# A change to a kernel

A Trainium2 kernel in Tile for eight cores. Each change is traced through the code before it is run; then its result is given, and at the end why.

## The inputs

From the reference program:

~~~python
kernel_name = 'mk_perceiver_d1_seqx_r2_49ff15'
~~~

The reference program's inputs, by name, type and shape, before any split over the cores:

~~~text
x: bfloat16 [1, 512, 512]
ctx_768: bfloat16 [1, 8192, 384]
L0_xattn_Wq: bfloat16 [512, 1024]
L0_xattn_Wk: bfloat16 [384, 1024]
L0_xattn_Wv: bfloat16 [384, 1024]
L0_xattn_Wo: bfloat16 [1024, 512]
L0_xattn_bo: bfloat16 [512]
L0_attn_Wq: bfloat16 [512, 512]
L0_attn_Wk: bfloat16 [512, 512]
L0_attn_Wv: bfloat16 [512, 512]
L0_attn_Wo: bfloat16 [512, 512]
L0_ffn_router_w: bfloat16 [512, 8]
L0_ffn_w_in: bfloat16 [8, 512, 512]
L0_ffn_b_in: bfloat16 [8, 512]
L0_ffn_w_out: bfloat16 [8, 512, 512]
L0_ffn_b_out: bfloat16 [8, 512]
~~~

## The kernel

This version passes the check below.

~~~python
import math
import ml_dtypes
import numpy as np
import concourse.bass as bass
import concourse.tile as tile
from concourse import mybir
BF = mybir.dt.bfloat16
F32 = mybir.dt.float32
ACT = mybir.ActivationFunctionType
ALU = mybir.AluOpType
GROUPS = [list(range(8))]
NC = 8
EPS = 1e-5
BIG = 3.0e38
RLO, RHI = 2.0**-100, 2.0**60
def input_shard_spec():
    ax = ("core_a", "core_b", "hbm")
    return {
        "x": (None, ax, None),
        "ctx_768": (None, ax, None),
        "L0_attn_Wq": (ax, None),
        "L0_attn_Wk": (ax, None),
        "L0_attn_Wv": (ax, None),
        "L0_attn_Wo": (ax, None),
    }
def _tables():
    bf = ml_dtypes.bfloat16
    cst = np.zeros((128, 272), np.float32)
    cst[:, 0:128] = np.eye(128)
    for r in range(8):
        for xx in range(16):
            cst[16 * r + xx, 128 + xx] = 1.0
    cst[:, 144:272] = 1.0
    inv = (1.0 / 10000.0 ** (np.arange(0, 32, 2, dtype=np.float32) / np.float32(32))).astype(np.float32)
    pos = np.arange(512, dtype=np.float32)
    fr = np.outer(pos, inv).astype(np.float32)
    cos, sin = np.cos(fr), np.sin(fr)
    rope = np.zeros((8, 128, 4, 64), np.float32)
    sc = -1.0 / math.sqrt(32.0)
    for d in range(128):
        j = d % 32
        f = j % 16
        sg = -1.0 if j < 16 else 1.0
        for r in range(8):
            p = slice(64 * r, 64 * r + 64)
            rope[r, d, 0] = cos[p, f]
            rope[r, d, 1] = sg * sin[p, f]
            rope[r, d, 2] = cos[p, f] * sc
            rope[r, d, 3] = sg * sin[p, f] * sc
    mask = np.zeros((8, 128, 4, 8, 16), np.float32)
    t, r, xx = np.meshgrid(np.arange(4), np.arange(8), np.arange(16), indexing="ij")
    tok = 64 * r + 16 * t + xx
    for c in range(8):
        for i in range(128):
            mask[c, i] = np.where(tok > 64 * c + i % 64, BIG, 0.0)
    return cst.astype(bf), rope.reshape(8, 128, 256), mask.reshape(8, 128, 512).astype(bf)
class Kernel:
    slow = False
    def __init__(self, tc, ins, outs, tabs):
        self.tc, self.nc, self.ins, self.outs, self.tabs = tc, tc.nc, ins, outs, tabs
    def load(self):
        nc, sp, ins = self.nc, self.sp, self.ins
        cst_d, rope_d, mask_d = self.tabs
        S, A = nc.sync, nc.scalar
        pid = nc.sync.partition_id()
        self.junk = sp.tile([128, 512], BF, name="junk")
        nc.vector.memset(self.junk[:], 0.0)
        self.x0 = sp.tile([64, 512], BF, name="x0")
        S.dma_start(out=self.x0[:], in_=ins["x"][0])
        self.cst = sp.tile([128, 272], BF, name="cst")
        A.dma_start(out=self.cst[:], in_=cst_d[:, :])
        self.ctx = [sp.tile([128, 4, 384], BF, tag=("kall", "cx1")[i], name=f"ctx{i}") for i in range(2)]
        cv = ins["ctx_768"][0].rearrange("(k p) c -> p k c", p=128)
        wqv = ins["L0_xattn_Wq"][:, :].rearrange("(c p) n -> p c n", p=128)
        wkv = ins["L0_xattn_Wk"][:, :].rearrange("(c p) n -> p c n", p=128)
        wvv = ins["L0_xattn_Wv"][:, :].rearrange("(c p) n -> p c n", p=128)
        self.wq = sp.tile([128, 4, 1024], BF, tag="wq", name="wq")
        self.wk = [sp.tile([128, 3, n], BF, name=f"wk{n}") for n in (256, 768)]
        self.wv = [sp.tile([128, 3, n], BF, name=f"wv{n}") for n in (256, 768)]
        A.dma_start(out=self.wq[:, :, 0:512], in_=wqv[:, :, 0:512])
        S.dma_start(out=self.ctx[0][:], in_=cv[:, 0:4, :])
        A.dma_start(out=self.wk[0][:], in_=wkv[:, :, 0:256])
        S.dma_start(out=self.ctx[1][:], in_=cv[:, 4:8, :])
        A.dma_start(out=self.wv[0][:], in_=wvv[:, :, 0:256])
        self.aw = sp.tile([128, 2, 512], BF, name="aw")
        self.bo = sp.tile([64, 512], BF, name="bo")
        self.rope = sp.tile([128, 4, 64], F32, name="rope")
        self.mask = sp.tile([128, 512], BF, name="mask")
        self.wrb = sp.tile([128, 4, 8], BF, name="wrb")
        self.bin = sp.tile([128, 512], BF, name="bin")
        nc.gpsimd.memset(self.bin[:], 0.0)
        self.bout = sp.tile([128, 512], BF, name="bout")
        nc.gpsimd.memset(self.bout[:], 0.0)
        self.late = []
        self.late.append((self.wk[1][:], wkv[:, :, 256:1024]))
        self.late.append((self.wv[1][:], wvv[:, :, 256:1024]))
        for k, n in enumerate(("Wq", "Wk", "Wv", "Wo")):
            self.late.append((self.aw[64 * (k % 2) : 64 * (k % 2) + 64, k // 2, :], ins[f"L0_attn_{n}"][:, :]))
        self.late.append((self.wq[:, :, 512:1024], wqv[:, :, 512:1024]))
        self.late.append((self.bo[:], ins["L0_xattn_bo"][:].unsqueeze(0).to_broadcast([64, 512])))
        self.late.append((self.rope[:].rearrange("p a b -> p (a b)"), rope_d[bass.ds(pid, 1), :, :].rearrange("o p f -> (o p) f")))
        self.late.append((self.mask[:], mask_d[bass.ds(pid, 1), :, :].rearrange("o p f -> (o p) f")))
        self.late.append((self.wrb[:], ins["L0_ffn_router_w"][:, :].rearrange("(c p) n -> p c n", p=128)))
        self.late.append((self.bin[0:8, :], ins["L0_ffn_b_in"][:, :]))
        self.late.append((self.bout[0:8, :], ins["L0_ffn_b_out"][:, :]))
        self.wo = sp.tile([128, 8, 512], BF, name="wo")
        self.win = [sp.tile([128, 4, 512], BF, name=f"win{e}") for e in range(8)]
        self.wout = [sp.tile([128, 4, 512], BF, name=f"wout{e}") for e in range(6)]
        wov = ins["L0_xattn_Wo"][:, :].rearrange("(c p) n -> p c n", p=128)
        self.bulk = [(self.wo[:, 0:4, :], wov[:, 0:4, :]), (self.wo[:, 4:8, :], wov[:, 4:8, :])]
        self.bulk += [(self.win[e][:], ins["L0_ffn_w_in"][e].rearrange("(c p) n -> p c n", p=128)) for e in range(8)]
        self.bulk += [(self.wout[e][:], ins["L0_ffn_w_out"][e].rearrange("(c p) n -> p c n", p=128)) for e in range(6)]
        self.ident = self.cst[:, 0:128]
        self.sel = self.cst[:, 128:144]
        self.mhalf = sp.tile([128, 1], F32, name="mhalf")
        nc.gpsimd.memset(self.mhalf[:], -0.5)
        self.id32 = sp.tile([64, 64], F32, name="id32")
        nc.gpsimd.tensor_copy(self.id32[:], self.cst[0:64, 0:64])
        self.wr = sp.tile([128, 4, 8], F32, name="wr")
    def late_weights(self):
        w = self.sp.tile([128, 2, 4, 512], BF, tag="wq", name="wout67")
        for e in (6, 7):
            self.wout.append(w[:, e - 6])
            self.bulk.append((w[:, e - 6], self.ins["L0_ffn_w_out"][e].rearrange("(c p) n -> p c n", p=128)))
    def load_late(self, behind):
        for k, (dst, src) in enumerate(self.late):
            d = self.nc.sync.dma_start(out=dst, in_=src)
            self.after(d, behind)
    def load_bulk(self, behind):
        if not self.bulk:
            return
        dst, src = self.bulk.pop(0)
        d = self.nc.sync.dma_start(out=dst, in_=src)
        self.after(d, behind)
    def after(self, late, early):
        if self.slow:
            return
        self.tc.add_manual_dep(late.ins, early.ins.name, mybir.DependencyInfo(mybir.DependencyClass.Sync, mybir.DependencyReason.DATA), reason="paced load")
    def wcol(self, w, c, j):
        return w[0][:, c, 128 * j : 128 * j + 128] if j < 2 else w[1][:, c, 128 * j - 256 : 128 * j - 128]
    def kvbank(self, dt=F32):
        return self.pp.tile([128, 512 if dt is F32 else 1024], dt, tag="kv", name="kvb", bufs=1)
    def sbank(self):
        return self.ps.tile([128, 2, 512], F32, tag="s", name="sb", bufs=3)
    def obank(self):
        return self.pp.tile([128, 512], F32, tag="o", name="ob", bufs=1)
    def bank(self):
        return self.ps.tile([128, 512], F32, tag="b", name="bk", bufs=6)
    def warm(self, n, d):
        for _ in range(n):
            self.nc.tensor.matmul(d, lhsT=self.junk[:, 0:128], rhs=self.junk[:], start=True, stop=True)
    def layernorm(self, src, tag, fp32=False, sb=None, fill=0):
        nc, sp = self.nc, self.sp
        st = sp.tile([64, 6], F32, name=f"st{tag}")
        nc.vector.bn_stats(out=st[:], in_=src)
        mv = sp.tile([64, 2], F32, name=f"mv{tag}")
        nc.vector.bn_aggr(out=mv[:], in_=st[:])
        ve = sp.tile([64, 1], F32, name=f"ve{tag}")
        nc.vector.tensor_scalar(ve[:], mv[:, 1:2], EPS, None, ALU.add)
        rs = sp.tile([64, 1], F32, name=f"rs{tag}")
        nc.gpsimd.tensor_tensor(rs[:], ve[:], self.mhalf[0:64, :], op=ALU.pow)
        dt = F32 if fp32 else BF
        xn = sp.tile([64, 512], dt, tag="xf" if fp32 else "xn", name=f"xn{tag}")
        nc.vector.tensor_scalar(xn[:], src if sb is None else sb, mv[:, 0:1], rs[:], ALU.subtract, ALU.mult)
        if fill:
            self.warm(fill, self.obank()[:])
        ps = self.obank()[:] if fp32 else self.obank()[:].bitcast(BF)
        ident = self.id32[:] if fp32 else self.ident[0:64, 0:64]
        for c in range(4):
            nc.tensor.transpose(ps[:, 64 * c : 64 * c + 64], xn[:, 128 * c : 128 * c + 128], ident)
        xt = sp.tile([128, 4, 64], BF, name=f"xt{tag}")
        nc.vector.tensor_copy(xt[:].rearrange("p c t -> p (c t)"), ps[:, 0:256])
        if not fp32:
            return xt
        x32 = sp.tile([128, 4, 64], F32, name=f"x32{tag}")
        nc.scalar.copy(x32[:].rearrange("p c t -> p (c t)"), ps[:, 0:256])
        return xt, x32
    def front(self):
        nc, sp = self.nc, self.sp
        self.qm = [sp.tile([128, 256], BF, name=f"qm{h}") for h in range(2)]
        self.qall = [sp.tile([128, 8, 256], BF, tag=f"qall{h}", name=f"qall{h}") for h in range(2)]
        self.xta = self.layernorm(self.x0[:], "a", fill=10)
    def proj_q(self, h, cc):
        nc = self.nc
        ps = self.kvbank()
        for d in range(4):
            for c in range(4):
                nc.tensor.matmul(ps[:, 64 * d : 64 * d + 64], lhsT=self.wq[:, c, 512 * h + 128 * d : 512 * h + 128 * d + 128], rhs=self.xta[:, c, :], start=c == 0, stop=c == 3)
        nc.vector.tensor_copy(self.qm[h][:], ps[:, 0:256])
        inc = cc.remote_dma_broadcast_einops(self.qall[h][:], self.qm[h][:], remote_sem=cc.sems[10 + h], repeat="R p f -> S p R f")
        cc.wait_inc(cc.sems[10 + h], inc, acquire=[self.qall[h][:]])
    def ctx_transpose(self, i):
        nc, sp = self.nc, self.sp
        self.ctxT[i] = sp.tile([128, 3, 512], BF, name=f"ctxT{i}")
        for c in range(3):
            ps = self.sbank()[:].rearrange("p a n -> p (a n)").bitcast(BF)
            for k in range(4):
                nc.tensor.transpose(ps[:, 128 * k : 128 * k + 128], self.ctx[i][:, k, 128 * c : 128 * c + 128], self.ident)
            if c % 2 == 0:
                nc.vector.tensor_copy(self.ctxT[i][:, c, :], ps[:, 0:512])
            else:
                nc.scalar.copy(self.ctxT[i][:, c, :], ps[:, 0:512])
    def weights_exchange(self, cc):
        nc, sp = self.nc, self.sp
        wt = sp.tile([128, 2, 4, 128], BF, name="wtl")
        ps = self.kvbank(BF)
        for g in range(2):
            for c in range(4):
                o = (4 * g + c) * 128
                nc.tensor.transpose(ps[:, o : o + 128], self.aw[:, g, 128 * c : 128 * c + 128], self.ident)
        nc.vector.tensor_copy(wt[:, 0].rearrange("p c o -> p (c o)"), ps[:, 0:512])
        nc.vector.tensor_copy(wt[:, 1].rearrange("p c o -> p (c o)"), ps[:, 512:1024])
        dv = self.wt[:].rearrange("p g c w (r o) -> p g (c w) r o", r=8)
        sv = wt[:].rearrange("p g c (w o) -> p g (c w) o", w=2)
        for h in range(2):
            inc = cc.remote_dma_broadcast_einops(dv[:, h], sv[:, h], remote_sem=cc.sems[8 + h], repeat="R p m o -> S p m R o")
            cc.wait_inc(cc.sems[8 + h], inc, acquire=[self.wt[:, h]])
    def rotated_weights(self, c, u, behind):
        sv = self.wt[:, 0, c].rearrange("p w (h u j) -> p (w h) u j", u=2, j=16)
        dv = self.wrot[:, c].rearrange("p w (h u j) -> p (w h) u j", u=2, j=16)
        self.after(self.nc.vector.tensor_copy(dv[:, :, u, :], sv[:, :, 1 - u, :]), behind)
    def proj_k(self, j, i, ps=None):
        nc = self.nc
        ps = self.kvbank() if ps is None else ps
        for c in range(3):
            nc.tensor.matmul(ps[:], lhsT=self.wcol(self.wk, c, j), rhs=self.ctxT[i][:, c, :], start=c == 0, stop=c == 2)
        self.KT[j, i] = self.sp.tile([128, 512], BF, tag=f"KT{i}", name=f"KT{i}", bufs=2)
        nc.vector.tensor_copy(self.KT[j, i][:], ps[:])
    def proj_v(self, j, i, ps=None):
        nc = self.nc
        ps = self.kvbank() if ps is None else ps
        for k in range(4):
            for c in range(3):
                nc.tensor.matmul(ps[:, 128 * k : 128 * k + 128], lhsT=self.ctxT[i][:, c, 128 * k : 128 * k + 128], rhs=self.wcol(self.wv, c, j), start=c == 0, stop=c == 2)
        self.V[j, i] = self.Vb[i][j % 2]
        nc.vector.tensor_copy(self.V[j, i][:, :, :, 0:64], ps[:].rearrange("p (k a d) -> p k a d", k=4, a=2))
    def alloc_kv(self):
        sp = self.sp
        self.KT, self.V = {}, {}
        self.Vb = [[sp.tile([128, 4, 2, 65], BF, name=f"V{i}{k}") for k in range(2)] for i in range(2)]
        for v in self.Vb[0] + self.Vb[1]:
            self.nc.gpsimd.memset(v[:, :, :, 64:65], 1.0)
        self.recv = [sp.tile([128, 4, 256], BF, name=f"recv{j}") for j in range(8)]
        self.wt = sp.tile([128, 2, 4, 2, 512], BF, tag="wt", name="wtall")
        self.wrot = sp.tile([128, 4, 2, 512], BF, name="wrot")
        self.OT = [sp.tile([128, 64], BF, name=f"OT{j}") for j in range(8)]
    def qk(self, u):
        nc = self.nc
        j, hq, kp = u // 8, (u // 4) % 2, u % 4
        s = self.sbank()
        for i in range(2):
            k = 2 * kp + i
            for a in range(2):
                p = slice(64 * a, 64 * a + 64)
                q = self.qall[j // 4][p, :, 64 * (j % 4) + 32 * hq : 64 * (j % 4) + 32 * hq + 32].rearrange("p r (t x) -> p t r x", t=2)
                nc.tensor.matmul(s[:, a, 256 * i : 256 * i + 256], lhsT=self.KT[j, k // 4][p, 128 * (k % 4) : 128 * (k % 4) + 128], rhs=q, start=True, stop=not self.slow)
            if self.slow:
                self.subtract_max(s, j, hq, i)
        P = self.sp.tile([128, 2, 512], BF, tag="P", name="P", bufs=4)
        self.exps[u] = nc.scalar.activation(out=P[:], in_=s[:], func=ACT.Exp, scale=0.125)
        self.P[u] = P
    def pv(self, u, cc):
        nc = self.nc
        j, hq, kp = u // 8, (u // 4) % 2, u % 4
        if kp == 0:
            self.O = self.obank()
        P, O = self.P.pop(u), self.O
        for i in range(2):
            k = 2 * kp + i
            for a in range(2):
                for t in range(2):
                    o = 65 * (2 * t + a)
                    nc.tensor.matmul(O[:, o : o + 65], lhsT=P[:, a, 256 * i + 128 * t : 256 * i + 128 * t + 128], rhs=self.V[j, k // 4][:, k % 4, a, :], start=(k == 0 and a == 0 and t == 0), stop=(k == 7), skip_group_check=True)
        if kp == 3:
            if hq == 0:
                self.osb = self.sp.tile([128, 4, 4, 64], BF, tag="osb", name="osb", bufs=2)
            osb = self.osb
            ov = O[:, 0:260].rearrange("p (t a f) -> p t a f", t=2, a=2)
            nc.vector.tensor_copy(osb[:, 2 * hq : 2 * hq + 2, 0:2, :], ov[:, :, :, 0:64])
            lb = self.sp.tile([128, 2, 2, 1], F32, tag="lb", name="lb", bufs=2)
            (nc.scalar.copy if u == 63 else nc.vector.tensor_copy)(lb[:], ov[:, :, :, 64:65])
            nc.vector.tensor_copy(osb[:, 2 * hq : 2 * hq + 2, 2:4, :], lb[:].to_broadcast([128, 2, 2, 64]))
            if hq == 1:
                inc = cc.remote_dma_broadcast_einops(self.recv[j][:], osb[:].rearrange("p t a f -> p t (a f)"), remote_sem=cc.sems[j], rearrange="R (S p) t f -> S (R p) t f")
                cc.wait_inc(cc.sems[j], inc, acquire=[self.recv[j][:]])
    def combine(self, j, bank=None):
        nc = self.nc
        ps = (bank or self.kvbank)()
        r = self.recv[j]
        for g in (1, 0):
            for t in range(4):
                nc.tensor.matmul(ps[:, 64 * g + 16 * t : 64 * g + 16 * t + 16], lhsT=r[:, t, 128 * g : 128 * g + 128], rhs=self.sel, start=True, stop=True)
        rinv = self.sp.tile([128, 64], F32, tag="rinv", name="rinv", bufs=2)
        cb = self.sp.tile([128, 128], F32, tag="comb", name="comb")
        nc.vector.tensor_copy(cb[:], ps[:, 0:128])
        nc.vector.reciprocal(rinv[:], cb[:, 64:128])
        nc.vector.tensor_tensor(self.OT[j][:], cb[:, 0:64], rinv[:], op=ALU.mult)
        self.in_range(j, rinv)
    def in_range(self, j, rinv):
        if self.slow:
            return
        g = self.nc.gpsimd
        if j == 0:
            self.ok = self.sp.tile([128, 64], F32, name="ok")
            g.memset(self.ok[:], 1.0)
        for k, (lim, op) in enumerate(((RLO, ALU.is_ge), (RHI, ALU.is_le))):
            c = self.sp.tile([128, 64], F32, tag=f"rc{k}", name=f"rc{k}")
            g.tensor_scalar(c[:], rinv[:], lim, None, op)
            g.tensor_tensor(self.ok[:], self.ok[:], c[:], op=ALU.mult)
    def cross(self):
        nc, tc = self.nc, self.tc
        self.exps, self.P = {}, {}
        self.ctxT = [None, None]
        shared = [r[:] for r in self.recv] + [self.wt[:]] + [q[:] for q in self.qall] + ([self.mall[:]] if self.slow else [])
        with tc.collective(replica_groups=GROUPS, shared_outs=shared, sems=13) as cc:
            self.proj_q(0, cc)
            self.ctx_transpose(0)
            if self.slow:
                self.load_late(None)
                self.ctx_transpose(1)
                self.proj_q(1, cc)
                self.late_weights()
                self.max_pass(cc)
            self.proj_k(0, 0)
            if not self.slow:
                self.ctx_transpose(1)
            self.proj_k(0, 1, self.obank()[:])
            self.qk(0)
            if not self.slow:
                self.load_late(self.exps[0])
            self.proj_v(0, 0)
            self.proj_v(0, 1, self.obank()[:])
            for s in range(32):
                j, r = s // 4, s % 4
                for u in (2 * s + 1, 2 * s + 2):
                    if u < 64:
                        self.qk(u)
                if r == 0 and j > 1:
                    self.combine(j - 2)
                if s > 0:
                    self.pv(2 * s - 1, cc)
                if j < 7:
                    (self.proj_k if r < 2 else self.proj_v)(j + 1, r % 2)
                elif r == 1:
                    self.wops = self.kvbank()
                    self.residual()
                if j == 7 and r:
                    for m in (2 * r - 2, 2 * r - 1):
                        self.wo_mm(m)
                self.pv(2 * s, cc)
                if s == 3:
                    self.weights_exchange(cc)
                if s == 6 and not self.slow:
                    self.proj_q(1, cc)
                    self.late_weights()
                if s == 10:
                    self.after(nc.vector.tensor_copy(self.wr[:], self.wrb[:]), self.exps[20])
                if 17 <= s < 25:
                    self.rotated_weights((s - 17) // 2, (s - 17) % 2, self.exps[2 * s])
                if s >= 6:
                    self.load_bulk(self.exps[2 * s])
            self.pv(63, cc)
            self.combine(6, self.obank)
            self.wo_mm(6)
    def residual(self):
        for b in (self.x0, self.bo):
            self.nc.tensor.matmul(self.wops[0:64, :], lhsT=self.ident[0:64, 0:64], rhs=b[:], start=b is self.x0, stop=False)
    def wo_mm(self, m):
        self.nc.tensor.matmul(self.wops[0:64, :], lhsT=self.OT[m][:], rhs=self.wo[:, m, :], start=False, stop=m == 7)
    def combine7(self):
        nc = self.nc
        self.warm(2, self.bank()[:])
        ps = self.obank()
        r = self.recv[7]
        for g in (1, 0):
            for t in range(4):
                nc.tensor.matmul(ps[:, 64 * g + 16 * t : 64 * g + 16 * t + 16], lhsT=r[:, t, 128 * g : 128 * g + 128], rhs=self.sel, start=True, stop=True)
        self.warm(3, self.bank()[:])
        rinv = self.sp.tile([128, 64], F32, tag="rinv", name="rinv", bufs=2)
        nc.vector.reciprocal(rinv[:], ps[:, 64:128])
        nc.vector.tensor_tensor(self.OT[7][:], ps[:, 0:64], rinv[:], op=ALU.mult)
        self.in_range(7, rinv)
        self.wo_mm(7)
        self.x1 = self.sp.tile([64, 512], F32, tag="x1", name="x1")
        nc.scalar.copy(self.x1[:], self.wops[0:64, :])
    def all_in_range(self):
        nc = self.nc
        if self.slow:
            return
        f = self.bank()
        nc.tensor.matmul(f[0:1, 0:8], lhsT=self.cst[:, 144:145], rhs=self.kall[:, :, 256], start=True, stop=True)
        fm = self.sp.tile([1, 1], F32, name="fm")
        nc.vector.tensor_reduce(out=fm[:], in_=f[0:1, 0:8], axis=mybir.AxisListType.X, op=ALU.min)
        nc.vector.tensor_scalar(self.redo[:], fm[:], 127.5, None, ALU.is_lt)
    def self_attn(self, cc):
        nc, sp, tc = self.nc, self.sp, self.tc
        kall, vall = self.kall, self.vall
        xt = self.layernorm(self.wops[0:64, :], "b", sb=self.x1[:], fill=9)
        wt, wr = self.wt, self.wrot
        kx = sp.tile([128, 258], BF, name="kx")
        qk = [sp.tile([128, 4, 64], BF, name="qk0")[:], kx[:, 0:256].rearrange("p (c i) -> p c i", c=4)]
        if not self.slow:
            okm = sp.tile([128, 2], F32, name="okm")
            nc.vector.tensor_reduce(out=okm[:, 0:1], in_=self.ok[:], axis=mybir.AxisListType.X, op=ALU.min)
            nc.gpsimd.tensor_copy(kx[:, 256:258], okm[:, 0:1].to_broadcast([128, 2]))
        else:
            nc.gpsimd.memset(kx[:, 256:258], 1.0)
        def proj(u):
            ts = []
            for g, w in ((0, wt[:, 0]), (1, wr)):
                s = self.bank()
                t = sp.tile([128, 4, 64], F32, tag=f"rt{g}", name=f"rt{g}")
                for d in range(4):
                    for c in range(4):
                        nc.tensor.matmul(s[:, 64 * d : 64 * d + 64], lhsT=w[:, c, u, 128 * d : 128 * d + 128], rhs=xt[:, c, :], start=c == 0, stop=c == 3)
                tab = self.rope[:, (2 if u == 0 else 0) + g, :].unsqueeze(1).to_broadcast([128, 4, 64])
                nc.vector.tensor_tensor(t[:], s[:, 0:256].rearrange("p (c i) -> p c i", c=4), tab, op=ALU.mult)
                ts.append(t)
            nc.vector.tensor_tensor(qk[u], ts[0][:], ts[1][:], op=ALU.add)
        proj(1)
        inc = cc.remote_dma_broadcast_einops(kall[:], kx[:], remote_sem=cc.sems[0], repeat="R p f -> S p R f")
        proj(0)
        ps = self.bank()
        for c in range(4):
            nc.tensor.matmul(ps[0:64, :], lhsT=xt[:, c, :], rhs=wt[:, 1, c, 0, :], start=c == 0, stop=c == 3)
        vs = sp.tile([64, 512], BF, tag="vs", name="vs")
        nc.scalar.copy(vs[:], ps[0:64, :])
        inc2 = cc.remote_dma_broadcast_einops(vall[:], vs[:], remote_sem=cc.sems[1], repeat="R (t x) f -> S (R x) t f", sizes={"t": 4})
        cc.wait_inc(cc.sems[0], inc, acquire=[kall[:]])
        cc.wait_inc(cc.sems[1], inc2, acquire=[vall[:]])
        self.all_in_range()
        x2p = self.x2p = self.kvbank()
        self.warm(2, x2p[:])
        O = self.obank()
        L = sp.tile([128, 8], F32, name="L")
        R = sp.tile([128, 8], F32, name="R")
        on = sp.tile([128, 2, 4, 32], BF, name="on")
        S, PT, PP = {}, {}, {}
        def score(a):
            p = slice(32 * a, 32 * a + 32)
            for b in range(2):
                s = S[2 * a + b] = self.bank()
                for u in range(2):
                    c = 2 * b + u
                    kk = kall[p, :, 64 * c : 64 * c + 64].rearrange("p r (t x) -> p t r x", t=4)
                    nc.tensor.matmul(s[64 * u : 64 * u + 64, :], lhsT=qk[0][p, c, :], rhs=kk, start=True, stop=True)
        def soft(n):
            s = S[n][:]
            m = sp.tile([128, 1], F32, tag="am", name="am", bufs=4)
            nc.vector.tensor_tensor_reduce(out=s, in0=s, in1=self.mask[:], scale=1.0, scalar=BIG, op0=ALU.add, op1=ALU.min, accum_out=m[:])
            PP[n] = sp.tile([128, 512], BF, tag="P", name="AP", bufs=4)
            nc.scalar.activation(out=PP[n][:], in_=s, func=ACT.Exp, scale=-1.0, bias=m[:], accum_out=L[:, n : n + 1])
        def trans(n):
            pt = S[n][:].bitcast(BF)
            for t in range(4):
                nc.tensor.transpose(pt[:, 128 * t : 128 * t + 128], PP[n][:, 128 * t : 128 * t + 128], self.ident)
            PT[n] = sp.tile([128, 512], BF, tag="APT", name="APT", bufs=4)
            if n in (4, 6):
                nc.scalar.copy(PT[n][:], pt[:, 0:512])
            else:
                nc.vector.tensor_copy(PT[n][:], pt[:, 0:512])
        def pv(n):
            a, b = n // 2, n % 2
            v = vall[:].rearrange("p t (b u a d) -> p t b u a d", b=2, u=2, a=4)
            for t in range(4):
                nc.tensor.matmul(O[:, 64 * n : 64 * n + 64], lhsT=PT[n][:, 128 * t : 128 * t + 128], rhs=v[:, t, b, :, a, :], start=t == 0, stop=t == 3)
        def norm(lo, hi):
            nc.vector.reciprocal(R[:, 2 * lo : 2 * hi], L[:, 2 * lo : 2 * hi])
            ov = O[:].rearrange("p (a b f) -> p b a f", a=4, b=2)
            rv = R[:].rearrange("p (a b) -> p b a", b=2)
            for u in range(2):
                p = slice(64 * u, 64 * u + 64)
                nc.vector.tensor_tensor(on[p, :, lo:hi, :], ov[p, :, lo:hi, 32 * u : 32 * u + 32], rv[p, :, lo:hi].unsqueeze(3).to_broadcast([64, 2, hi - lo, 32]), op=ALU.mult)
        for a in range(3):
            score(a)
        for n in range(4):
            soft(n)
        trans(0)
        self.warm(1, x2p[:])
        soft(4)
        trans(1)
        self.warm(1, x2p[:])
        soft(5)
        trans(2)
        pv(0)
        score(3)
        soft(6)
        trans(3)
        pv(1)
        self.warm(1, x2p[:])
        soft(7)
        trans(4)
        pv(2)
        pv(3)
        self.warm(1, x2p[:])
        trans(5)
        pv(4)
        nc.tensor.matmul(x2p[0:64, :], lhsT=self.id32[:], rhs=self.x1[:], start=True, stop=False)
        trans(6)
        pv(5)
        norm(0, 3)
        trans(7)
        pv(6)
        pv(7)
        norm(3, 4)
        pt = self.bank()[:].bitcast(BF)
        for b in range(2):
            nc.tensor.transpose(pt[:, 128 * b : 128 * b + 128], on[:, b].rearrange("p a d -> p (a d)"), self.ident)
        onT = sp.tile([128, 4, 64], BF, name="onT")
        nc.vector.tensor_copy(onT[:].rearrange("p c i -> p (c i)"), pt[:, 0:256])
        self.warm(1, self.bank()[:])
        for c in range(4):
            nc.tensor.matmul(x2p[0:64, :], lhsT=onT[:, c, :], rhs=wt[:, 1, c, 1, :], start=False, stop=c == 3)
        self.x2 = sp.tile([64, 512], F32, tag="xb", name="x2")
        nc.scalar.copy(self.x2[:], x2p[0:64, :])
    def moe(self):
        nc, sp, tc = self.nc, self.sp, self.tc
        xt, x32 = self.layernorm(self.x2p[0:64, :], "c", fp32=True, sb=self.x2[:], fill=9)
        lg = self.kvbank()
        H = [self.bank() for b in range(4)]
        self.expert_in(0, xt, H[0][:], (0,))
        for c in range(4):
            nc.tensor.matmul(lg[0:64, 0:8], lhsT=x32[:, c, :], rhs=self.wr[:, c, :], start=c == 0, stop=c == 3)
        top = sp.tile([64, 8], F32, name="top")
        nc.vector.max(out=top[:], in_=lg[0:64, 0:8])
        nm = sp.tile([64, 1], F32, name="nm")
        nc.vector.tensor_scalar(nm[:], top[:, 0:1], -1.0, None, ALU.mult)
        ex = sp.tile([64, 8], F32, name="ex")
        es = sp.tile([64, 1], F32, name="es")
        nc.scalar.activation(out=ex[:], in_=lg[0:64, 0:8], func=ACT.Exp, bias=nm[:], accum_out=es[:])
        mk = sp.tile([64, 8], F32, name="mk")
        nc.vector.scalar_tensor_tensor(out=mk[:], in0=lg[0:64, 0:8], scalar=top[:, 1:2], in1=ex[:], op0=ALU.is_ge, op1=ALU.mult)
        er = sp.tile([64, 1], F32, name="er")
        nc.vector.reciprocal(er[:], es[:])
        gate = sp.tile([64, 8], BF, name="gate")
        nc.vector.tensor_scalar(gate[:], mk[:], er[:], None, ALU.mult)
        self.expert_in(0, xt, H[0][:], (1,))
        self.expert_in(1, xt, H[1][:])
        self.expert_in(2, xt, H[2][:])
        G = self.obank()
        for e in range(8):
            nc.tensor.matmul(G[:, 64 * e : 64 * e + 64], lhsT=gate[:, e : e + 1].to_broadcast([64, 128]), rhs=self.ident[0:64, 0:64], start=True, stop=True)
        gt = self.bank()
        nc.tensor.matmul(gt[0:8, 0:64], lhsT=gate[:], rhs=self.ident[0:64, 0:64], start=True, stop=True)
        Gs = sp.tile([128, 8, 64], BF, name="Gs")
        nc.vector.tensor_copy(Gs[:].rearrange("p e i -> p (e i)"), G[:])
        gts = sp.tile([128, 64], BF, name="gts")
        nc.gpsimd.memset(gts[:], 0.0)
        nc.vector.tensor_copy(gts[0:8, :], gt[0:8, 0:64])
        self.expert_in(3, xt, H[3][:])
        hgs = [self.expert_act(b, H[b][:], Gs) for b in range(4)]
        Y = [self.kvbank(), self.obank()]
        zs = [slice(256 * z, 256 * z + 256) for z in range(2)]
        for z in range(2):
            nc.tensor.matmul(Y[z][0:64, 0:256], lhsT=gts[:], rhs=self.bout[:, zs[z]], start=True, stop=False, skip_group_check=True)
        oall = self.oall
        ob = [sp.tile([64, 256], BF, name=f"ob{z}") for z in range(2)]
        with tc.collective(replica_groups=GROUPS, shared_outs=[o[:] for o in oall], sems=2) as cc:
            for z in range(2):
                for b in range(4):
                    for u in range(2):
                        e = 2 * b + u
                        for d in range(4):
                            h = d % 2
                            nc.tensor.matmul(Y[z][64 * h : 64 * h + 64, 0:256], lhsT=hgs[b][:, u, d, :], rhs=self.wout[e][:, d, zs[z]], start=(h == 1 and e == 0 and d == 1), stop=(e == 7 and d >= 2), skip_group_check=True)
                yh = sp.tile([64, 256], F32, tag=f"rt{z}", name="yh")
                nc.vector.tensor_tensor(yh[:], Y[z][64:128, 0:256], self.x2[:, zs[z]], op=ALU.add)
                nc.vector.tensor_tensor(ob[z][:], Y[z][0:64, 0:256], yh[:], op=ALU.add)
                inc = cc.remote_dma_broadcast_einops(oall[z][:], ob[z][:], remote_sem=cc.sems[z], repeat="R p f -> S p R f")
                cc.wait_inc(cc.sems[z], inc, acquire=[oall[z][:]])
                eng = nc.sync if z == 0 else nc.scalar
                eng.dma_start(out=self.outs[0][0].rearrange("(r p) f -> p r f", r=8)[:, :, zs[z]], in_=oall[z][:])
    def expert_in(self, b, xt, H, us=(0, 1)):
        nc = self.nc
        for u in us:
            e = 2 * b + u
            for d in range(4):
                o = H[:, 256 * u + 64 * d : 256 * u + 64 * d + 64]
                nc.tensor.matmul(o, lhsT=self.bin[:, 128 * d : 128 * d + 128], rhs=self.ident[:, e : e + 1].to_broadcast([128, 64]), start=True, stop=False)
                for c in range(4):
                    nc.tensor.matmul(o, lhsT=self.win[e][:, c, 128 * d : 128 * d + 128], rhs=xt[:, c, :], start=False, stop=c == 3)
    def expert_act(self, b, H, Gs):
        nc, sp = self.nc, self.sp
        hg = sp.tile([128, 2, 4, 64], BF, tag="hg", name="hg", bufs=2)
        nc.scalar.activation(out=hg[:].rearrange("p e d i -> p (e d i)"), in_=H, func=ACT.Gelu_apprx_tanh)
        hh = sp.tile([128, 2, 4, 64], BF, tag="P", name="hh", bufs=4)
        for u in range(2):
            nc.vector.tensor_tensor(hh[:, u], hg[:, u], Gs[:, 2 * b + u, :].unsqueeze(1).to_broadcast([128, 4, 64]), op=ALU.mult)
        return hh
    def run(self):
        tc = self.tc
        with tc.sbuf_pool(name="sb", bufs=1) as self.sp, tc.psum_pool(name="ps", bufs=1) as self.pp, tc.manual_schedule(engines={mybir.EngineType.PE, mybir.EngineType.Activation}):
            self.load()
            self.alloc_kv()
            with tc.psum_pool(name="ps2", bufs=1) as self.ps:
                self.front()
                self.cross()
            with tc.psum_pool(name="ps3", bufs=1) as self.ps:
                self.kall = self.sp.tile([128, 8, 258], BF, tag="kall", name="kall")
                self.vall = self.sp.tile([128, 4, 512], BF, tag="cx1", name="vall")
                self.oall = [self.sp.tile([64, 8, 256], BF, tag=f"qall{z}", name=f"oall{z}") for z in range(2)]
                with tc.collective(replica_groups=GROUPS, shared_outs=[self.kall[:], self.vall[:]], sems=2) as cc:
                    self.combine7()
                    self.self_attn(cc)
                self.moe()
class MaxKernel(Kernel):
    slow = True
    def alloc_kv(self):
        super().alloc_kv()
        self.mall = self.sp.tile([128, 8, 64], BF, tag="vs", name="mall")
    def max_pass(self, cc):
        nc, sp = self.nc, self.sp
        mx = sp.tile([128, 4, 16], BF, name="mx")
        for j in range(8):
            for i in range(2):
                self.proj_k(j, i)
            q2 = sp.tile([128, 4, 8, 16], BF, tag="osb", name="q2", bufs=2)
            for t in range(4):
                nc.vector.tensor_copy(q2[:, t], self.qall[j // 4][:, :, 64 * (j % 4) + 16 * t : 64 * (j % 4) + 16 * t + 16])
            for t in range(4):
                for a in range(2):
                    p = slice(64 * a, 64 * a + 64)
                    s = self.sbank()
                    for i in range(2):
                        nc.tensor.matmul(s[:, i, :], lhsT=q2[p, t].rearrange("p r x -> p (r x)"), rhs=self.KT[j, i][p, :], start=True, stop=True)
                    nc.vector.tensor_reduce(out=mx[:, t, 2 * j + a : 2 * j + a + 1], in_=s[:], axis=mybir.AxisListType.XY, op=ALU.max)
        inc = cc.remote_dma_broadcast_einops(self.mall[:], mx[:].rearrange("p t h -> p (t h)"), remote_sem=cc.sems[12], repeat="R p f -> S p R f")
        cc.wait_inc(cc.sems[12], inc, acquire=[self.mall[:]])
        gm = sp.tile([128, 64], F32, tag="rc0", name="gm")
        nc.vector.tensor_reduce(out=gm[:], in_=self.mall[:].rearrange("p r f -> p f r"), axis=mybir.AxisListType.X, op=ALU.max)
        gn = sp.tile([128, 64], BF, name="gn")
        nc.vector.tensor_scalar(gn[:], gm[:], -1.0, None, ALU.mult)
        ps = self.kvbank(BF)
        nc.tensor.transpose(ps[0:64, 0:128], gn[:], self.ident)
        self.neg = sp.tile([64, 128], BF, name="neg")
        nc.vector.tensor_copy(self.neg[:], ps[0:64, 0:128])
    def subtract_max(self, s, j, hq, i):
        for a in range(2):
            for t in range(2):
                o = 256 * i + 128 * t
                r = 16 * (2 * hq + t) + 2 * j + a
                self.nc.tensor.matmul(s[:, a, o : o + 128], lhsT=self.ident[0:64, r : r + 1].to_broadcast([64, 128]), rhs=self.neg[:], start=False, stop=t == 1)
def kernel(tc: tile.TileContext, ins: dict, outs: list) -> None:
    nc = tc.nc
    tabs = [nc.inline_tensor(v, name=f"tab{i}") for i, v in enumerate(_tables())]
    with tc.sbuf_pool(name="flag", bufs=1) as fp:
        redo = fp.tile([1, 1], mybir.dt.int32, name="redo")
        k = Kernel(tc, ins, outs, tabs)
        k.redo = redo
        k.run()
        flag = nc.values_load(redo[0:1, 0:1], min_val=0, max_val=1)
        with tc.If(flag > 0):
            MaxKernel(tc, ins, outs, tabs).run()
~~~

## The check

Each version is built for the chip and then run in the instruction-level simulator with its race detector on. The run must end, and the outputs must be finite and agree with the reference within bounds. A version can fail by a data race, a semaphore race, a deadlock, NaN or inf, wrong values, a read of memory that it has not written, or a refusal by the build. The simulator fills memory that was never written with NaN and refuses most reads of bytes that still belong to an earlier tile. Tile gives a tile its slot at its first write; tiles of one tag take their slots in the order in which the code first writes them, while other ready work may be reordered; a deadlock over slots is found when the kernel is built.

## Change 1, to the kernel above

~~~diff
--- before.py
+++ after.py
@@ -649,5 +649,5 @@
         k.redo = redo
         k.run()
         flag = nc.values_load(redo[0:1, 0:1], min_val=0, max_val=1)
-        with tc.If(flag > 0):
+        with tc.If(flag < 1):
             MaxKernel(tc, ins, outs, tabs).run()
~~~

### Trace

1. The diff has one hunk. `with tc.If(flag > 0):` becomes `with tc.If(flag < 1):`. No tile, bank, tag or semaphore line is altered; only which runs enter `MaxKernel(...).run()`.

2. Value of `flag`. `all_in_range` multiplies a ones column, `self.cst[:, 144:145]`, with `kall[:, :, 256]`, giving one sum over 128 partitions per core. `ok` starts at 1.0 and is multiplied by 0/1 tests of `rinv` against 2^-100 and 2^60. For ordinary float32 draws the denominators, sums of exp(0.125 s), lie well inside, so each sum is 128, `fm` = 128, and `is_lt` 127.5 gives `redo` = 0. The old condition skips the block; the new one enters it. All cores hold the same eight sums, so all take the same branch. `redo` lies in pool `flag`, outside both runs, and is written before `values_load`.

3. The outcome therefore rests on the slow path. Does it lean on something only the fast path makes? `after` and `in_range` return at once; `self.ok` is never made, and `self_attn` takes the else branch, `nc.gpsimd.memset(kx[:, 256:258], 1.0)`. `all_in_range` returns before touching `self.redo`, which `MaxKernel` lacks. These reads close.

4. Loads. `load_late(None)` is traced before `proj_q(1, cc)` and `max_pass`. `proj_q(1)` reads `wq[:, :, 512:1024]` and `proj_k(j>=2)` reads `wk[1]`, both in `self.late`. `late_weights` comes after `proj_q(1)`, so `wout67` takes tag `wq` after its last reader. At s == 6 the `not self.slow` guard prevents a second pass. `exps[20]` exists at s = 10, since `qk(22)` has run.

5. `max_pass`. For j = 0, `q2[p, t]` is 64 rows by 128 columns (r x); the output is 128 queries by 512 keys per bank, i = 0, 1. `mx[:, t, 2*j+a]` takes the XY maximum over 1024 local keys. At j = 7, a = 1 the index is 15, the last. All 64 columns are written before the broadcast to `mall` [128, 8, 64], and sem 12 exists because `sems=13`. `KT` has two slots per i; each j uses one per i, and j = 2 waits for j = 0's matmuls. `q2` needs 1024 bytes in tag `osb`, whose other tile is 2048.

6. Does row choice match? `neg` row is 16t + h. `subtract_max` uses `16 * (2 * hq + t) + 2 * j + a`: first trip j=0, hq=0 gives t*16+a; last gives 48+14+1 = 63. Columns of `s` are ordered t, r, x by the rearranged `q`, matching `neg`'s (r x). At scale 0.125 the exponent becomes 0.125(s - max). Rounding to bf16 shifts all keys of a query alike on every core, and cancels in `combine`.

7. PSUM bits. In `sbank`, each `a` fills one 2 KiB bank. For i = 0 `start=True` writes columns 0–255, then two `start=False` matmuls add on 0–127 and 128–255. For i = 1 a new start clears the bank's bits; the PSUM page of the Trainium skill says bits and not data are cleared. Columns 0–255 are already complete, so nothing is lost. The adds for i = 1 find their bits set. The last, t = 1, carries `stop=True`.

8. Banks: `kv` 1, `o` 1, `s` 3 × 2 = 8 in all. `mall` takes tag `vs`, 1024 bytes, as does `vs` later; `gm` reads `mall` well before `vs` is copied.

9. Second run against the first. Both write `self.outs[0][0]` by `nc.sync` for z = 0 and `nc.scalar` for z = 1. The DMA page of the Trainium skill says queue order alone does not order DMAs; Tile must put the completion wait in. Tile generates all semaphores from access history and schedules the block as a unit. Peers' remote writes into the new `qall` could arrive while a slow core is still in the first run; `shared_outs` declares those buffers to the collective, the same mechanism that guards `kall` over `ctx0`. The collective's internals are not printed.

10. Building: the block was already traced and scheduled before, slots included; only the comparison differs, and `flag < 1` is within 0..1. A cycle over slots would have stopped the passing version too.

11. Weighing: the fallback now overwrites the outputs with its own equally valid result. The riskiest access is the second write of `outs` and the remote writes at the run boundary, closed by Tile's tracking and `tc.collective(... shared_outs=shared ...)`. A pass is expected.

Verdict before the run: it passes the check (chance of passing: 83 in 100).

### Result

The version failed with a data race.

~~~text
concourse.bass_interp.WorkerRaceCondition: Worker process crashed during simulation: 2 (exit code 1), 3 (exit code 1), 4 (exit code 1), 5 (exit code 1), 6 (exit code 1), 7 (exit code 1), 8 (exit code 1)
Worker 2 raised bass_rust.PsumBankConflict: PSUM bank conflict (core 1): PE WRITE(sb_3199) and the earlier PE WRITE(sb_3199) both use PSUM bank 3, partitions 0-31, and nothing orders them: the earlier instruction is PE instruction #3687 and engine PE is only synchronized with PE instructions through #3677. PSUM collision: two Tensor Engine matmuls from different row tiles (stationary operands at SBUF partitions 64 and 0, tiling mode 64x128) write the same PSUM bank quadrant (partitions 0-127 and 0-127) without ordering. The PE array runs different row tiles of one tiling mode concurrently; on  [cut]
Prior Instruction I-3201 :  PE Matmult out=[dt.float32@sb_3199_set+512:[[1024, 128], [1, 256]]] in=[dt.bfloat16@qall0_2660_set+131072:[[2048, 64], [16, 2], [256, 8], [1, 16]], dt.bfloat16@KT0_3191_set+32768:[[512, 64], [1, 128]]] start_tensor_calc=True stop_tensor_calc=False tile_size=(64, 128) tile_position=(64, 0) ldweights=False  layer=timed_kernel
Current Instruction I-3204 :  PE Matmult out=[dt.float32@sb_3199_set+512:[[1024, 128], [1, 128]]] in=[dt.bfloat16@neg_3185_set:[[128, 64], [1, 128]], dt.bfloat16@cst_2585_set+1:[[272, 64], [0, 128]]] start_tensor_calc=False stop_tensor_calc=False tile_size=(64, 128) tile_position=(0, 0) ldweights=False  layer=timed_kernel
Prior Instruction Traceback:
File "kernel.py", line 653, in kernel
MaxKernel(tc, ins, outs, tabs).run()
File "kernel.py", line 597, in run
self.cross()
File "kernel.py", line 328, in cross
self.qk(0)
File "kernel.py", line 256, in qk
~~~

## Trying a fix

The conflict is in the newly entered slow path. In `qk(0)` with i = 0 and a = 1, I-3201 reads `KT0` at offset 32768 = 64 × 512, partition 64, and writes `sb_3199` from +512, the a = 1 bank. I-3204 is `subtract_max` with r = 1 (t = 0): its `cst` operand at +1 and `neg` start at partition 0, yet it adds into that bank. The 64x128 row tiles 64 and 0 run concurrently; queue order does not separate them. `if tc.If(flag < 1)` set it off by running `MaxKernel`. The message is cut after "on". A repair can keep each bank on one row tile while retaining the accumulation. Duplicating `neg` at partitions 64-127 does so for every i, t, hq and j; `max_pass` already gives each `sbank` one row tile.

~~~diff
--- before.py
+++ after.py
@@ -629,16 +629,18 @@
         gm = sp.tile([128, 64], F32, tag="rc0", name="gm")
         nc.vector.tensor_reduce(out=gm[:], in_=self.mall[:].rearrange("p r f -> p f r"), axis=mybir.AxisListType.X, op=ALU.max)
-        gn = sp.tile([128, 64], BF, name="gn")
-        nc.vector.tensor_scalar(gn[:], gm[:], -1.0, None, ALU.mult)
+        gn = sp.tile([128, 128], BF, name="gn")
+        for a in range(2):
+            nc.vector.tensor_scalar(gn[:, 64 * a : 64 * a + 64], gm[:], -1.0, None, ALU.mult)
         ps = self.kvbank(BF)
-        nc.tensor.transpose(ps[0:64, 0:128], gn[:], self.ident)
-        self.neg = sp.tile([64, 128], BF, name="neg")
-        nc.vector.tensor_copy(self.neg[:], ps[0:64, 0:128])
+        nc.tensor.transpose(ps[:, 0:128], gn[:], self.ident)
+        self.neg = sp.tile([128, 128], BF, name="neg")
+        nc.vector.tensor_copy(self.neg[:], ps[:, 0:128])
     def subtract_max(self, s, j, hq, i):
         for a in range(2):
+            p = slice(64 * a, 64 * a + 64)
             for t in range(2):
                 o = 256 * i + 128 * t
-                r = 16 * (2 * hq + t) + 2 * j + a
-                self.nc.tensor.matmul(s[:, a, o : o + 128], lhsT=self.ident[0:64, r : r + 1].to_broadcast([64, 128]), rhs=self.neg[:], start=False, stop=t == 1)
+                r = 64 * a + 16 * (2 * hq + t) + 2 * j + a
+                self.nc.tensor.matmul(s[:, a, o : o + 128], lhsT=self.ident[p, r : r + 1].to_broadcast([64, 128]), rhs=self.neg[p, :], start=False, stop=t == 1)
 def kernel(tc: tile.TileContext, ins: dict, outs: list) -> None:
     nc = tc.nc
~~~

Both matmul kinds now use row tile 0 for a = 0 and row tile 64 for a = 1, so neither bank mixes row tiles. Identity column 64a + r selects the duplicate of the same `neg` row, up to index 127. `gn` grows by 128 bytes per partition; `neg` keeps its 256-byte row. The remaining risk is a second fault in the slow path, such as remote writes at the run boundary, which the first stop could have hidden. Chance of passing: 77 in 100.

The patched version passed the check.

The run confirms that one row tile per bank removes the conflict, and that no second fault at the run boundary stops this check; the patched version was not run on a chip. It cures the fault and keeps all of the change, at the price of 128 more bytes per partition in `gn` and a second `tensor_scalar`. The cause misquotes a line: "`if tc.If(flag < 1)`" is `with tc.If(flag < 1):`. The printed code shows no other place to mend.

## Why change 1 failed

The deciding rule, in the message and on the PSUM page of the Trainium skill, is that different row tiles of one tiling mode must not write one bank quadrant unordered. Before the change the untaken branch kept these lines from running. The failing form can go wrong on a chip too: for two such writes in flight together that page gives error 1004 at 4 or more fp32 columns per matmul, and these write 256 and 128. Whether this very pair meets depends on timing, which nothing in the code guards.

The trace in hindsight. Step 7 went wrong. It followed `start`, the cleared bits and the column ranges of `sbank`, and took matmuls issued one after another into a bank as ordered. It never set the partitions of the two stationary operands side by side: `self.KT[j, k // 4][p, ...]` against `self.ident[0:64, ...]`, both written to `s[:, a, ...]`.

Step 3 asked only whether fast-path state was missing. Step 10 leaned on the block having been built before, but the build does not report this race; it shows only when the instructions run. Step 2 correctly worked out that the change enters the block.

Step 11 ranked the second write of `outs` and the remote writes at the run boundary as riskiest; the message names no such fault, and the patched version passed with both left as they were. Its claim of an "equally valid result" did not hold for the version as traced; the passing run bears it out, within the check's bounds, for the patched version.

To carry over. When a change makes a never-run branch execute, check every pair of matmuls that write the same quadrant of one PSUM bank, accumulating or not, for stationary operands that lie in different row tiles of one tiling mode. Start flags and queue order do not make such a pair safe; a real wait or an explicit drain between the two, one row tile for both, or separate banks does.
